# Language tower: spectral frame encoder, local attention and routed LSTM experts

A Trainium2 kernel in raw Bass, and a series of changes to it. Each change is traced through the code, then its result is given.

The kernel runs 16 steps of 512 tokens on five engine streams that are ordered only by hand-written semaphores. A prologue encodes STEPS * NFR = 144 frames: the tensor engine multiplies the DFT matrix by one-hot samples in six chunks of 384 columns, the scalar engine squares, the vector engine adds, and a square root and a projection follow. The result goes through `enc_dram` into the rows of `table` from ENC0 on, beside the token embedding. Each step then walks 32 slots, one LSTM gate of one of eight experts per slot, while `front` computes embedding, attention and routing of the next step in the same slots. Early buffers share bytes with later ones (`onehot64` with `qbd`, `mag` with `vz`, several with `tmp`), so waits on counts such as `s_dft` and `s_enc` also guard reuse.

## The inputs

The reference program's inputs, by name, type and shape:

~~~text
x: int32 [16, 512]
L0_tok_emb_table: float32 [16, 89]
L0_tok_proj_w: float32 [528, 39]
L0_tok_proj_b: float32 [39]
L0_attn_W_qkv: float32 [128, 384]
L0_attn_b_qkv: float32 [384]
L0_attn_W_out: float32 [128, 128]
L0_attn_b_out: float32 [128]
L0_ffn_router_w: float32 [128, 8]
L0_ffn_router_b: float32 [8]
L0_ffn_Wi: float32 [8, 128, 512]
L0_ffn_Wh: float32 [8, 128, 512]
L0_ffn_b: float32 [8, 512]
L0_ffn_Wo: float32 [8, 128, 128]
L0_ffn_bo: float32 [8, 128]
~~~

## The kernel

This version passes the check below. Parts that the changes do not touch are left out, as marked.

~~~python
import concourse.bass as bass
from concourse import mybir
from contextlib import ExitStack
def lm_tower_kernel(nc, x_ids, frame_ids, emb_table, proj_w, proj_b, w_qkv, b_qkv, w_out, b_out,
                    router_w, router_b, wi, wh, b_lstm, wo, bo,
                    dft, vocab_col, vocab_rows, frame_rows, ident_dram, head_ones, band, parity, expert_m8, out):
    f32, f16, bf16, i32 = mybir.dt.float32, mybir.dt.float16, mybir.dt.bfloat16, mybir.dt.int32
    ALU = mybir.AluOpType
    ACT = mybir.ActivationFunctionType
    X = mybir.AxisListType.X
    P = 128
    STEPS, SEQ = x_ids.shape
    VOCAB, D_EMB = 16, 89
    D = w_out.shape[0]
    D_ENC = D - D_EMB
    NFFT, NFREQ = dft.shape[0], dft.shape[2]
    NFR = SEQ // NFFT + 1
    HEADS, DH = 8, 16
    NW = 64
    TF = SEQ - NW
    CH = TF // NW
    PAD = 8
    QB = 16
    KB = QB + 2 * PAD
    NBLK = TF // QB
    HB = NBLK // 2
    E = wi.shape[0]
    K = 2
    TILES = SEQ // P
    EPS = 1e-5
    W_SCALE, V_SCALE = 2.0 ** 6, 2.0 ** 8
    UNSCALE = 1.0 / (W_SCALE * V_SCALE)
    I, F, G, O = 0, 1, 2, 3
    ORDER = (I, G, F, O)
    HI, LO = 0, 1
    NG = 4
    Q_SCALE = 2.0 ** 4
    SP_AT = dict(ids=0, qbd=6, vz=8, rows=28)
    PE_AT = dict(emb=1, xT=3, qkv=4, summary=7, window=8, feature=14, values=18, proj=20, x2T=22,
                 logits=23, maskT=27, bias=29)
    ACT_AT = dict(h=1, xn=2, xT=3, qkv=4, split=5, summary=9, window=11, pr_hi=15, feature=16, xn2=21, x2T=22,
                  choice=25, maskT=27)
    DVE_AT = dict(onehot=0, moments=1, pw=5, q_lo=5, kv_lo=6, v_win=7, w_max=8, s_max=9, s_sub=10, w_sum=11,
                  w_out=12, s_sum=13, s_norm=14, f_max=15, p_lo=16, p_T=16, f_sum=17, f_part=18, attn=19,
                  moments2=20, x_lo=23, choice1=24, choice2=25, weights=26, bias=30)
    MASKS_AT = 29
    XM_AT = 30
    ENC0 = 32
    ctx = ExitStack()
    with ctx:
        def sb(name, shape, dt=f32):
            return ctx.enter_context(nc.sbuf_tensor(name, shape, dt))
        def pb(name, shape, dt=f32):
            return ctx.enter_context(nc.psum_tensor(name, shape, dt))
        def sem(name):
            return ctx.enter_context(nc.semaphore(name))
# ... lines 57 to 60 left out
        C = sb("C", [P, E, K * SEQ])
# ... lines 62 to 123 left out
        band_sb = sb("band_sb", [P, KB], f32)
        bandb = sb("bandb", [P, KB], bf16)
        par_sb = sb("par_sb", [P, 2])
        m8_sb = sb("m8_sb", [P, E])
        vcol = sb("vcol", [VOCAB, 1])
        mhalf = sb("mhalf", [P, TILES])
        mones = sb("mones", [P, TILES])
        gates = pb("gates", [P, 2, K * SEQ])
        yp = pb("yp", [P, TILES, D])
        FB = pb("FB", [P, SEQ])
        FA = pb("FA", [P, 2, SEQ])
        stage = C[:, :, :]
        wi_st, wh_st = stage[:, 0:4, :], stage[:, 4:8, :]
        wo_st = xm[:, 0, :, :, :].rearrange("p k v t -> p (k v t)").bitcast(f32)
        NBJ = STEPS * NFR
        fid = tmp[0:NFFT, 1, 0:NBJ].bitcast(i32)
        onehot64 = qbd[0:NFFT, 0:VOCAB * NBJ]
        mag = vz[0:NFREQ, 0:VOCAB * NBJ]
        dft_sb = tmp[0:NFFT, 2, 0:2 * NFREQ]
        vrow = tmp[0:NFFT, 2, 128:128 + VOCAB]
        pw_sb = tmp[0:NFREQ, 3, 0:VOCAB * D_ENC]
        pbias = tmp[0:1, 4, 0:D_ENC]
        encA = tmp[:, 4, 128:128 + D_ENC]
        encB = tmp[0:NBJ - P, 4, 256:256 + D_ENC]
        SC = 384
        NSC = VOCAB * NBJ // SC
        sq = tmp[0:NFREQ, 0:2, 0:SC]
        enc_dram = nc.dram_tensor("enc_scratch", (NBJ, D_ENC), f32, kind="Internal").ap()
        mask_dram = nc.dram_tensor("mask_scratch", (STEPS, K * E, SEQ), f16, kind="Internal").ap()
        s_wi_load = sem("s_wi_load")
        s_wh_load = sem("s_wh_load")
        s_wo_load = sem("s_wo_load")
        s_const = sem("s_const")
        s_stft_in = sem("s_stft_in")
        s_zero = sem("s_zero")
        s_whi = sem("s_whi")
        s_wlo = sem("s_wlo")
        s_prep = sem("s_prep")
        s_oh64 = sem("s_oh64")
        s_dft = sem("s_dft")
        s_sq = sem("s_sq")
        s_msq = sem("s_msq")
        s_mag = sem("s_mag")
        s_enc = sem("s_enc")
        s_enc_sb = sem("s_enc_sb")
        s_enc_out = sem("s_enc_out")
        s_czero = sem("s_czero")
        s_mask_in = [sem("s_mask_in0"), sem("s_mask_in1")]
        s_xm = sem("s_xm")
        s_gate = sem("s_gate")
        s_tanh = sem("s_tanh")
        s_u = sem("s_u")
        s_v = sem("s_v")
        s_c = sem("s_c")
        s_tc = sem("s_tc")
        s_h = sem("s_h")
        s_hhi = sem("s_hhi")
        s_hlo = sem("s_hlo")
        s_y = sem("s_y")
# ... lines 183 to 188 left out
        S = {n: sem("f_" + n) for n in names.split()}
        def is_zero(b):
            return isinstance(b, int) and b == 0
        def is_one(b):
            return isinstance(b, int) and b == 1
        def run_steps(eng, step):
            step(0, 0, True, False)
            with eng.Fori(0, (STEPS - 2) // 2) as pair:
                step(pair * 2 + 1, 1, False, False)
                step(pair * 2 + 2, 0, False, False)
            step(STEPS - 1, (STEPS - 1) % 2, False, True)
        def row(ap):
            return ap.rearrange("(a n) -> a n", a=1)
        consts = [
            (wqkv_sb[:, :], w_qkv), (bqkv_sb[:, :], b_qkv), (wout_sb[:, :], w_out),
            (rw_sb[:, :], router_w), (rb_sb[:, :], row(router_b).to_broadcast([P, E])), (bo_sb[:, :], bo),
            (bout_sb[:, :], row(b_out)), (ident[:, :], ident_dram), (hones[:, :], head_ones), (band_sb[:, :], band),
            (par_sb[:, :], parity), (m8_sb[:, :], expert_m8), (vcol[:, :], vocab_col),
            (bias_sb[:, :, :], b_lstm),
            (rows[0:ENC0 + NFR, :], frame_rows), (table[0:ENC0 + NFR, :], emb_table),
        ]
        block = ctx.enter_context(nc.Block())
        @block.sync
        def _(sp):
            def load(dst, src, s):
                sp.dma_start(dst, src).then_inc(s, 16)
            load(fid, frame_ids, s_stft_in)
            load(dft_sb, dft.rearrange("n c f -> n (c f)"), s_stft_in)
            load(vrow, vocab_rows, s_stft_in)
            load(pw_sb.rearrange("f (v o) -> f v o", v=VOCAB), proj_w.rearrange("(f v) o -> f v o", v=VOCAB), s_stft_in)
            load(pbias, proj_b.rearrange("(a n) -> a n", a=1), s_stft_in)
            for dst, src in consts:
                load(dst, src, s_const)
            load(wi_st.rearrange("p a (b n) -> p (a b) n", b=2), wi.rearrange("e i n -> i e n"), s_wi_load)
            load(wh_st.rearrange("p a (b n) -> p (a b) n", b=2), wh.rearrange("e i n -> i e n"), s_wh_load)
            load(wo_st.rearrange("p (e n) -> p e n", e=E), wo.rearrange("e i n -> i e n"), s_wo_load)
            sp.wait_ge(s_enc_sb, 2)
            load(enc_dram[0:P, :], encA, s_enc_out)
            load(enc_dram[P:NBJ, :], encB, s_enc_out)
            sp.wait_ge(s_enc_out, 32)
            def front(t, b):
                if t == SP_AT["ids"]:
                    sp_ids(b)
                if t == SP_AT["qbd"]:
                    sp.wait_ge(S["qlo"], b + 1)
                    if not is_zero(b):
                        sp.wait_ge(S["S"], b)
                    for h in range(HEADS):
                        load(qbd[DH * h:DH * h + DH, h * TF:(h + 1) * TF], qperm[DH * h:DH * h + DH, :], S["qbd"])
                if t == SP_AT["vz"]:
                    sp.wait_ge(S["vwin"], b + 1)
                    if not is_zero(b):
                        sp.wait_ge(S["O"], b)
                    for g in range(4):
                        load(vz[32 * g:32 * g + 32, g * KB * NBLK:(g + 1) * KB * NBLK], vwin[32 * g:32 * g + 32, :], S["vz"])
                if t == SP_AT["rows"]:
                    sp.wait_ge(S["mrow"], b + 1)
                    sp.wait_ge(s_enc_out, 32)
                    load(mask_dram[bass.ds(b, 1), :, :].rearrange("a r t -> (a r) t"), mrow[:, :], S["mout"])
            def sp_ids(b):
                if not is_zero(b):
                    sp.wait_ge(S["onehot"], b)
                    sp.wait_ge(S["emb"], b)
                sp.wait_ge(s_enc_out, 32)
                load(ids[:, :], x_ids[bass.ds(b, 1), :].to_broadcast([VOCAB, SEQ]), S["ids"])
                load(table[ENC0:ENC0 + NFR, D_EMB:D],
                     enc_dram.rearrange("(b j) o -> b j o", j=NFR)[bass.ds(b, 1), :, :].rearrange("a j o -> (a j) o"),
                     S["enc"])
            def mask_in(s, e):
                if e == 0:
                    sp.wait_ge(S["mout"], (s + 1) * 16)
                if e >= 2 or not is_zero(s):
                    sp.wait_ge(s_xm, s * E + e - 1)
                sp.wait_ge(s_enc_out, 32)
                src = mask_dram[bass.ds(s, 1), :, :].rearrange("a (k e) t -> (a k) e t", k=K)[:, e, :]
                sp.dma_start(masks[:, e % 2, :, :], src.rearrange("(a k) t -> a k t", a=1)
                             .to_broadcast([P, K, SEQ])).then_inc(s_mask_in[e % 2], 16)
            def store(s, par):
                sp.wait_ge(s_yadd, (s + 1) * (K * E))
                sp.wait_ge(s_enc_out, 32)
                sp.dma_start(out[bass.ds(s, 1), :, :].rearrange("a (t p) d -> p (a t) d", p=P),
                             h2[:, par, :, :]).then_inc(s_out, 16)
            def step(s, par, first, last):
                for t in range(NG * E):
                    e, g = t // NG, t % NG
                    if t == 8 and not first:
                        store(s - 1, 1 - par)
                    if not last:
                        front(t, s + 1)
                    if g == 1 and e < E - 2:
                        mask_in(s, e + 2)
                    if t in (MASKS_AT, MASKS_AT + 1) and not last:
                        mask_in(s + 1, t - MASKS_AT)
            for t in range(NG * E):
                front(t, 0)
            mask_in(0, 0)
            mask_in(0, 1)
            run_steps(sp, step)
            store(STEPS - 1, (STEPS - 1) % 2)
            sp.wait_ge(s_out, 16 * STEPS)
        @block.tensor
        def _(pe):
            mm = nc.tensor.matmul
            pe.wait_ge(s_stft_in, 80)
            pe.wait_ge(s_oh64, 1)
            for c in range(NSC):
                if c >= 2:
                    pe.wait_ge(s_sq, 2 * (c - 1))
                for r in range(2):
                    mm(gates[0:NFREQ, c % 2, r * SEQ:r * SEQ + SC], dft_sb[:, r * NFREQ:(r + 1) * NFREQ],
                       onehot64[:, c * SC:(c + 1) * SC], start=True, stop=True).then_inc(s_dft, 1)
            pe.wait_ge(s_mag, 1)
            pe.wait_ge(s_prep, 1)
            for r, (c0, n) in enumerate(((0, P), (P, NBJ - P))):
                dst = (FA[0:n, r, 0:D_ENC])
                for v in range(VOCAB):
                    mm(dst, mag[:, v * NBJ + c0:v * NBJ + c0 + n], pw_sb[:, v * D_ENC:(v + 1) * D_ENC],
                       start=(v == 0), stop=False)
                mm(dst, ones1[0:1, 0:n], pbias, start=False, stop=True).then_inc(s_enc, 1)
            def front(t, b):
                b1 = b + 1
                if t == PE_AT["emb"]:
                    pe.wait_ge(S["onehot"], b1)
                    pe.wait_ge(S["enc"], 16 * b1)
                    for i in range(TILES):
                        last = mm(FB[:, i * D:(i + 1) * D], rows[:, i * P:(i + 1) * P], table[:, :],
                                  start=True, stop=True)
                    last.then_inc(S["emb"], 1)
                if t == PE_AT["xT"]:
                    pe.wait_ge(S["xn"], b1)
                    pe.wait_ge(S["hsb"], b1)
                    for i in range(TILES):
                        last = nc.tensor.transpose(FB[:, i * P:(i + 1) * P], xn[:, i, :], ident[:, :])
                    last.then_inc(S["xnTp"], 1)
                if t == PE_AT["qkv"]:
                    pe.wait_ge(S["xnT"], b1)
                    for j, dst, s in ((0, FA[:, 0, :], "qp"), (1, FA[:, 1, :], "kp"), (2, FB[:, :], "vp")):
                        mm(dst, wqkv_sb[:, j * D:(j + 1) * D], xnT[:, :], start=True, stop=True).then_inc(S[s], 1)
                if t == PE_AT["summary"]:
                    pe.wait_ge(S["pw"], b1)
                    pe.wait_ge(S["v"], b1)
                    mm(FB[:, :], hones[:, :], prod[:, :], start=True, stop=True).then_inc(S["sw"], 1)
                if t == PE_AT["window"]:
                    pe.wait_ge(S["qbd"], 128 * b1)
                    pe.wait_ge(S["klo"], b1)
                    for r in range(2):
# ... lines 335 to 344 left out
                if t == PE_AT["feature"]:
                    pe.wait_ge(S["pf"], b1)
                    mm(FB[:, 0:TF], hones[:, :], prod[:, 0:TF], start=True, stop=True).then_inc(S["sf"], 1)
                if t == PE_AT["values"]:
                    pe.wait_ge(S["prT"], b1)
# ... lines 350 to 405 left out
            def unit_y(s, e, k, yfirst):
                pe.wait_ge(s_hlo, s * E + e + 1)
                if not yfirst:
                    pe.wait_ge(s_yadd, s * (E * K) + e * K + k)
                for i in range(TILES):
                    tok = slice(k * SEQ + i * P, k * SEQ + (i + 1) * P)
                    mm(yp[:, i, :], Hs[:, e, HI, tok], wo_sb[:, e, HI, :], start=True, stop=False)
                    mm(yp[:, i, :], Hs[:, e, HI, tok], wo_sb[:, e, LO, :], start=False, stop=False)
                    last = mm(yp[:, i, :], Hs[:, e, LO, tok], wo_sb[:, e, HI, :], start=False, stop=True)
                last.then_inc(s_y, 1)
            def step(s, par, first, last):
                for t in range(NG * E):
                    e, g = t // NG, t % NG
                    unit_gate(s, e, g, first)
                    if g in (1, 3):
                        if e >= 2:
                            unit_y(s, e - 2, g // 2, first and e == 2 and g == 1)
                        elif not first:
                            unit_y(s - 1, e - 2 + E, g // 2, False)
                    if not last:
                        front(t, s + 1)
            pe.wait_ge(s_const, 16 * len(consts))
            pe.wait_ge(s_zero, 1)
            pe.wait_ge(s_prep, 4)
            for t in range(NG * E):
                front(t, 0)
            pe.wait_ge(s_wlo, 8)
            run_steps(pe, step)
            for e in (E - 2, E - 1):
                for k in range(K):
                    unit_y(STEPS - 1, e, k, False)
        @block.scalar
        def _(act):
            A = nc.scalar.activation
            for c in range(NSC):
                act.wait_ge(s_dft, 2 * c + 2)
                if c >= 1:
                    act.wait_ge(s_msq, c)
                for r in range(2):
                    A(sq[:, r, :], gates[0:NFREQ, c % 2, r * SEQ:r * SEQ + SC], ACT.Square).then_inc(s_sq, 1)
            act.wait_ge(s_msq, NSC)
            A(mag, mag, ACT.Sqrt).then_inc(s_mag, 1)
            def front(t, b):
                b1 = b + 1
                if t == ACT_AT["h"]:
                    act.wait_ge(S["emb"], b1)
                    if not is_zero(b):
                        act.wait_ge(S["h2"], b)
                    A(h_sb[:, :, :].rearrange("p t d -> p (t d)"), FB[:, :], ACT.Copy).then_inc(S["hsb"], 1)
                for at, ready, src, dst in (("xn", "nmr", lambda i: h_sb[:, i, :], "xn"),
                                            ("xn2", "nmr2", lambda i: h2[:, par_of(b), i, :], "xn2")):
                    if t == ACT_AT[at]:
                        act.wait_ge(S[ready], b1)
                        if at == "xn":
                            act.wait_ge(S["hsb"], b1)
                        for i in range(TILES):
                            last = A(xn[:, i, :], src(i), ACT.Identity, bias=nmr[:, i:i + 1], scale=rstd[:, i:i + 1])
                        last.then_inc(S[dst], 1)
                if t == ACT_AT["xT"]:
                    act.wait_ge(S["xnTp"], b1)
                    A(xnT[:, :], FB[:, :], ACT.Copy).then_inc(S["xnT"], 1)
                if t == ACT_AT["qkv"]:
                    act.wait_ge(s_prep, 4)
                    act.wait_ge(S["qp"], b1)
                    if not is_zero(b):
                        act.wait_ge(S["S"], b)
                    A(qT[:, :], FA[:, 0, :], ACT.Identity, bias=bqkv_sb[:, 0:1], scale=DH ** -0.5).then_inc(S["q"], 1)
                    act.wait_ge(S["q"], b1)
                    if not is_zero(b):
                        act.wait_ge(S["bp"], b)
                    A(qp16[:, :, HI].rearrange("p (q j) -> p j q", j=NBLK),
                      qT[:, NW:SEQ].rearrange("p (j q) -> p j q", j=NBLK), ACT.Copy, scale=Q_SCALE).then_inc(S["qhi"], 1)
                    act.wait_ge(S["kp"], b1)
                    A(kw[:, :], FA[:, 1, 0:NW], ACT.Identity, bias=bqkv_sb[:, 1:2])
                    A(kf[:, PAD:PAD + TF], FA[:, 1, NW:SEQ], ACT.Identity, bias=bqkv_sb[:, 1:2]).then_inc(S["k"], 1)
                    act.wait_ge(S["vp"], b1)
                    A(vw[:, :], FB[:, 0:NW], ACT.Identity, bias=bqkv_sb[:, 2:3])
                    A(vf[:, PAD:PAD + TF], FB[:, NW:SEQ], ACT.Identity, bias=bqkv_sb[:, 2:3]).then_inc(S["v"], 1)
                if t == ACT_AT["split"]:
                    if not is_zero(b):
                        act.wait_ge(S["mout"], 16 * b)
                    act.wait_ge(S["k"], b1)
                    A(khl[:, HI, :], kf[:, :], ACT.Copy, scale=Q_SCALE).then_inc(S["khi"], 1)
                    act.wait_ge(S["v"], b1)
                    A(vp16[:, :, HI], vf[:, :], ACT.Copy, scale=Q_SCALE).then_inc(S["vhi"], 1)
                if t == ACT_AT["summary"]:
                    act.wait_ge(S["dw"], b1)
                    A(ew[:, :], prod[:, :], ACT.Exp).then_inc(S["ew"], 1)
                if t == ACT_AT["window"]:
                    act.wait_ge(S["dS"], b1)
                    A(pr[:, :], pr[:, :], ACT.Exp, scale=1.0 / (Q_SCALE * Q_SCALE)).then_inc(S["eS"], 1)
                if t == ACT_AT["pr_hi"]:
                    act.wait_ge(S["pn"], b1)
                    A(pr16[:, :, HI], vwin[:, :], ACT.Copy, scale=V_SCALE).then_inc(S["phi"], 1)
                if t == ACT_AT["feature"]:
                    act.wait_ge(S["df"], b1)
                    A(ew[:, 0:TF], prod[:, 0:TF], ACT.Exp).then_inc(S["ef"], 1)
                if t == ACT_AT["x2T"]:
                    act.wait_ge(S["x2p"], b1)
                    A(x32[:, :], FB[:, :], ACT.Copy).then_inc(S["x32"], 1)
                    A(xs[:, par_of(b), HI, :], FB[:, :], ACT.Copy, scale=V_SCALE).then_inc(S["xhi"], 1)
                if t == ACT_AT["choice"]:
                    act.wait_ge(S["dd"], b1)
                    A(m4[:, 6, :], m4[:, 5, :], ACT.Exp).then_inc(S["ed"], 1)
                if t == ACT_AT["maskT"]:
                    act.wait_ge(S["mwp"], b1)
                    if not is_zero(b):
                        act.wait_ge(S["mout"], 16 * b)
                    A(mrow[:, :], FB[0:K * E, :], ACT.Copy).then_inc(S["mrow"], 1)
                    A(wT[:, :], FA[0:E, 1, :], ACT.Copy).then_inc(S["wT"], 1)
            def gate_tanh(s, e, g, first):
                gate = ORDER[g]
                act.wait_ge(s_gate, s * (E * NG) + e * NG + g + 1)
                if not (first and e == 0):
                    if gate == O:
                        act.wait_ge(s_hlo, s * E + e)
                    else:
                        act.wait_ge(s_c, s * E + e)
                A(tmp[:, gate, :], gates[:, g % 2, :], ACT.Tanh, bias=bias_sb[:, e, gate:gate + 1],
                  scale=UNSCALE).then_inc(s_tanh, 1)
            def cell_tanh(s, e):
                act.wait_ge(s_c, s * E + e + 1)
                A(tmp[:, 4, :], C[:, e, :], ACT.Tanh, scale=0.5).then_inc(s_tc, 1)
            def split_hi(s, e):
                act.wait_ge(s_h, s * E + e + 1)
                A(Hs[:, e, HI, :], tmp[:, O, :], ACT.Copy, scale=V_SCALE).then_inc(s_hhi, 1)
            def step(s, par, first, last):
                for t in range(NG * E):
                    e, g = t // NG, t % NG
                    gate_tanh(s, e, g, first)
                    if g == 0 and e:
                        split_hi(s, e - 1)
                    elif g == 0 and not first:
                        split_hi(s - 1, E - 1)
                    if g == 3:
                        cell_tanh(s, e)
                    if not last:
                        front(t, s + 1)
            par_of = lambda b: PAR[0]
            PAR = [0]
            def split_w_hi(src, dst, f, s_load):
                    act.wait_ge(s_load, 16)
                    v = src.rearrange("p a (b n) -> p (a b) n", b=2)
                    for c0, c1, half in ((0, 2, 0.5), (2, 3, 1.0), (3, 4, 0.5)):
                        A(dst[:, :, HI, c0 * P:c1 * P], v[:, :, c0 * P:c1 * P], ACT.Copy,
                          scale=W_SCALE * f * half).then_inc(s_whi, 1)
            split_w_hi(wi_st, wi_sb, 1.0, s_wi_load)
            act.wait_ge(s_enc, 2)
            A(encA, FA[:, 0, 0:D_ENC], ACT.Copy).then_inc(s_enc_sb, 1)
            A(encB, FA[0:NBJ - P, 1, 0:D_ENC], ACT.Copy).then_inc(s_enc_sb, 1)
            act.wait_ge(s_const, 16 * len(consts))
            split_w_hi(wh_st, wh_sb, 0.5, s_wh_load)
            act.wait_ge(s_wo_load, 16)
            A(wo_sb[:, :, HI, :], wo_st.rearrange("p (e n) -> p e n", e=E), ACT.Copy,
              scale=W_SCALE * 0.5).then_inc(s_whi, 1)
            for t in range(NG * E):
                front(t, 0)
            def step_p(s, par, first, last):
                PAR[0] = 1 - par
                step(s, par, first, last)
            run_steps(act, step_p)
            split_hi(STEPS - 1, E - 1)
        @block.vector
        def _(dve):
            V = nc.vector
            TT, TS, STT = V.tensor_tensor, V.tensor_scalar, V.scalar_tensor_tensor
            dve.wait_ge(s_stft_in, 80)
            TT(onehot64.rearrange("p (v n) -> p v n", v=VOCAB),
               fid.rearrange("p (a n) -> p a n", a=1).to_broadcast([NFFT, VOCAB, NBJ]),
               vrow.rearrange("p (v a) -> p v a", a=1).to_broadcast([NFFT, VOCAB, NBJ]), ALU.is_equal).then_inc(s_oh64, 1)
            V.memset(ones1[:, :], 1.0).then_inc(s_prep, 1)
            dve.wait_ge(s_const, 16 * len(consts))
            V.tensor_copy(identb[:, :], ident[:, :]).then_inc(s_prep, 1)
            V.tensor_copy(bandb[:, :], band_sb[:, :]).then_inc(s_prep, 1)
            TS(bqkv_sb[:, 0:1], bqkv_sb[:, 0:1], DH ** -0.5, None, ALU.mult)
            TS(bias_sb[:, :, I:F + 1], bias_sb[:, :, I:F + 1], 0.5, None, ALU.mult)
            TS(bias_sb[:, :, O:O + 1], bias_sb[:, :, O:O + 1], 0.5, None, ALU.mult).then_inc(s_prep, 1)
            for c in range(NSC):
                dve.wait_ge(s_sq, 2 * c + 2)
                TT(mag[:, c * SC:(c + 1) * SC], sq[:, 0, :], sq[:, 1, :], ALU.add).then_inc(s_msq, 1)
            def split_w_lo(a, b):
                parts = [(src.rearrange("p a (b n) -> p (a b) n", b=2)[:, :, c0 * P:c1 * P],
                          dst[:, :, :, c0 * P:c1 * P], W_SCALE * f * half)
                         for src, dst, f in ((wi_st, wi_sb, 1.0), (wh_st, wh_sb, 0.5))
                         for c0, c1, half in ((0, 2, 0.5), (2, 3, 1.0), (3, 4, 0.5))]
                parts.append((wo_st.rearrange("p (e n) -> p e n", e=E), wo_sb[:, :, :, :], W_SCALE * 0.5))
                for n, (src, dst, scale) in list(enumerate(parts))[a:b]:
                    dve.wait_ge(s_whi, n + 1)
                    STT(out=dst[:, :, LO, :], in0=src, scalar=scale, in1=dst[:, :, HI, :],
                        op0=ALU.mult, op1=ALU.subtract).then_inc(s_wlo, 1)
            def wait(name, n):
                dve.wait_ge(S[name], n)
            def norm_stats(src, names):
                for i in range(TILES):
                    last = V.bn_stats(stats[:, i, :], src(i))
                last.then_inc(S[names[0]], 1)
                return last
            def c3(ap, n):
                return ap.rearrange("p (n c) -> p n c", n=n)
            def bc(ap, n, c):
                return ap.rearrange("p (n a) -> p n a", a=1).to_broadcast([P, n, c])
            def front(t, b, q):
                b1 = b + 1
                if t == DVE_AT["onehot"]:
                    wait("ids", 16 * b1)
                    if not is_zero(b):
                        wait("emb", b)
                    TS(rows[0:VOCAB, :], ids[:, :], vcol[:, 0:1], None, ALU.is_equal).then_inc(S["onehot"], 1)
                if t == DVE_AT["moments"]:
                    wait("hsb", b1)
# ... lines 616 to 623 left out
                if t == DVE_AT["pw"]:
# ... lines 625 to 627 left out
                    TT(p3[:, :, 0], qT[:, 0:NW], kw[:, :], ALU.mult)
                    TT(p3[:, :, 1:CH + 1], bc(qT[:, 0:NW], NW, CH), c3(kf[:, PAD:PAD + TF], NW), ALU.mult).then_inc(S["pw"], 1)
                if t == DVE_AT["q_lo"]:
                    wait("qhi", b1)
                    STT(out=qp16[:, :, LO].rearrange("p (q j) -> p j q", j=NBLK),
                        in0=qT[:, NW:SEQ].rearrange("p (j q) -> p j q", j=NBLK), scalar=Q_SCALE,
                        in1=qp16[:, :, HI].rearrange("p (q j) -> p j q", j=NBLK),
                        op0=ALU.mult, op1=ALU.subtract).then_inc(S["qlo"], 1)
                if t == DVE_AT["kv_lo"]:
                    wait("khi", b1)
                    STT(out=khl[:, LO, :], in0=kf[:, :], scalar=Q_SCALE, in1=khl[:, HI, :],
                        op0=ALU.mult, op1=ALU.subtract).then_inc(S["klo"], 1)
                    wait("vhi", b1)
                    STT(out=vp16[:, :, LO], in0=vf[:, :], scalar=Q_SCALE, in1=vp16[:, :, HI],
                        op0=ALU.mult, op1=ALU.subtract).then_inc(S["vlo"], 1)
                if t == DVE_AT["v_win"]:
                    if not is_zero(b):
# ... lines 645 to 648 left out
                if t == DVE_AT["w_max"]:
# ... lines 650 to 652 left out
                    wait("mw", b1)
                    TT(c3(prod[:, :], NW), s3, bc(red[:, :], NW, CH + 1), ALU.subtract).then_inc(S["dw"], 1)
                if t == DVE_AT["w_sum"]:
                    wait("ew", b1)
# ... lines 657 to 661 left out
                    TT(p3[:, :, 0], e3[:, :, 0], vw[:, :], ALU.mult)
                    TT(p3[:, :, 1:CH + 1], e3[:, :, 1:CH + 1], c3(vf[:, PAD:PAD + TF], NW), ALU.mult).then_inc(S["ow"], 1)
                if t == DVE_AT["w_out"]:
                    wait("ow", b1)
# ... lines 666 to 668 left out
                    wait("iw", b1)
                    TT(oW[:, :], red3[:, :], red2[:, :], ALU.mult).then_inc(S["ow_c"], 1)
                    wait("ow_c", b1)
                    TT(c3(prod[:, 0:TF], NW), c3(qT[:, NW:SEQ], NW), bc(oW[:, :], NW, CH), ALU.mult).then_inc(S["pf"], 1)
                if t == DVE_AT["s_max"]:
                    wait("S", b1)
                    s4 = FA[:, :, 0:HB * KB].rearrange("p r (j k) -> p r j k", k=KB)
                    V.tensor_reduce(wred[:, 0, :].rearrange("p (r j) -> p r j", r=2), s4, axis=X, op=ALU.max).then_inc(S["mS"], 1)
                if t == DVE_AT["s_sub"]:
                    wait("mS", b1)
                    s4 = FA[:, :, 0:HB * KB].rearrange("p r (j k) -> p r j k", k=KB)
                    TT(pr[:, :].rearrange("p (r j k) -> p r j k", r=2, k=KB), s4,
                       wred[:, 0, :].rearrange("p (r j a) -> p r j a", r=2, a=1).to_broadcast([P, 2, HB, KB]),
                       ALU.subtract).then_inc(S["dS"], 1)
                if t == DVE_AT["f_max"]:
                    wait("sf", b1)
                    s3 = c3(FB[:, 0:TF], NW)
                    V.tensor_reduce(red[:, :], s3, axis=X, op=ALU.max).then_inc(S["mf"], 1)
                    wait("mf", b1)
                    TT(c3(prod[:, 0:TF], NW), s3, bc(red[:, :], NW, CH), ALU.subtract).then_inc(S["df"], 1)
                if t == DVE_AT["s_sum"]:
                    wait("eS", b1)
# ... lines 691 to 749 left out
                M = lambda i: m4[:, i, :]
# ... lines 751 to 780 left out
                if t == DVE_AT["weights"]:
# ... lines 782 to 793 left out
                    wait("wb", b1)
                    TT(mw[:, :, :], IX, IX2, ALU.add).then_inc(S["mwc"], 1)
                    TS(wy[:, q, :, 0, :], IX, UNSCALE, None, ALU.mult)
                    TS(wy[:, q, :, 1, :], IX2, UNSCALE, None, ALU.mult).then_inc(S["wys"], 1)
                if t == DVE_AT["bias"]:
                    wait("bp", b1)
                    flat = h2[:, q, :, :].rearrange("p t d -> p (t d)")
                    TT(flat, flat, FA[:, 0, :], ALU.add).then_inc(S["h2b"], 1)
            def masked_input(s, e, par, xfirst):
                dve.wait_ge(s_mask_in[e % 2], s * (16 * E // 2) + 16 * (e // 2 + 1))
                if e == 0:
                    dve.wait_ge(S["xlo"], s + 1)
                if not xfirst:
                    dve.wait_ge(s_gate, s * (E * NG) + (e - 1) * NG)
                xv = xs[:, par, :, :].rearrange("p (a v) t -> p a v t", a=1).to_broadcast([P, K, 2, SEQ])
                mv_ = masks[:, e % 2, :, :].rearrange("p k (a t) -> p k a t", a=1).to_broadcast([P, K, 2, SEQ])
                TT(xm[:, e % 2, :, :, :], xv, mv_, ALU.mult).then_inc(s_xm, 1)
            def hidden(s, e):
                dve.wait_ge(s_tc, s * E + e + 1)
                dve.wait_ge(s_tanh, s * (E * NG) + e * NG + 4)
                STT(out=tmp[:, O, :], in0=tmp[:, O, :], scalar=1.0, in1=tmp[:, 4, :],
                    op0=ALU.add, op1=ALU.mult).then_inc(s_h, 1)
            def hidden_lo(s, e):
                dve.wait_ge(s_hhi, s * E + e + 1)
                STT(out=Hs[:, e, LO, :], in0=tmp[:, O, :], scalar=V_SCALE, in1=Hs[:, e, HI, :],
                    op0=ALU.mult, op1=ALU.subtract).then_inc(s_hlo, 1)
            def input_part(s, e, first):
                dve.wait_ge(s_tanh, s * (E * NG) + e * NG + 2)
                if first:
                    STT(out=C[:, e, :], in0=tmp[:, I, :], scalar=1.0, in1=tmp[:, G, :],
                        op0=ALU.add, op1=ALU.mult).then_inc(s_c, 1)
                    return
                STT(out=tmp[:, I, :], in0=tmp[:, I, :], scalar=1.0, in1=tmp[:, G, :],
                    op0=ALU.add, op1=ALU.mult).then_inc(s_u, 1)
            def cell(s, e):
                dve.wait_ge(s_tanh, s * (E * NG) + e * NG + 3)
                STT(out=tmp[:, F, :], in0=tmp[:, F, :], scalar=1.0, in1=C[:, e, :],
                    op0=ALU.add, op1=ALU.mult).then_inc(s_v, 1)
                dve.wait_ge(s_v, s * E + e - E + 1)
                dve.wait_ge(s_u, s * E + e - E + 1)
                STT(out=C[:, e, :], in0=tmp[:, F, :], scalar=0.5, in1=tmp[:, I, :],
                    op0=ALU.mult, op1=ALU.add).then_inc(s_c, 1)
            def add_y(s, e, k, par):
                y1 = s * (E * K) + e * K + k
                dve.wait_ge(s_y, y1 + 1)
                if e == 0 and k == 0:
                    dve.wait_ge(S["h2b"], s + 1)
                else:
                    dve.wait_ge(s_yadd, y1)
                for i in range(TILES):
                    last = STT(out=h2[:, par, i, :], in0=yp[:, i, :], scalar=wy[:, par, i, k, e:e + 1],
                               in1=h2[:, par, i, :], op0=ALU.mult, op1=ALU.add)
                last.then_inc(s_yadd, 1)
            def step(s, par, first, last):
                for t in range(NG * E):
# ... lines 849 to 875 left out
                    if g == 2 and not first:
                        cell(s, e)
            dve.wait_ge(s_zero, 1)
            for t in range(NG * E):
                front(t, 0, 0)
# ... lines 881 to 884 left out
                if t == DVE_AT["moments2"]:
                    split_w_lo(6, 7)
                    dve.wait_ge(s_wlo, 7)
                    V.memset(Hs[:, 0, 0, 0:2], 0.0).then_inc(s_wlo, 1)
            masked_input(0, 0, 0, True)
# ... lines 890 to 892 left out
            add_y(STEPS - 1, E - 3, 1, (STEPS - 1) % 2)
            for e in (E - 2, E - 1):
                for k in range(K):
                    add_y(STEPS - 1, e, k, (STEPS - 1) % 2)
        @block.gpsimd
        def _(pool):
            G_ = nc.gpsimd
            G_.memset(kf[:, 0:PAD], 0.0)
            G_.memset(kf[:, PAD + TF:], 0.0)
            G_.memset(vf[:, 0:PAD], 0.0)
            G_.memset(vf[:, PAD + TF:], 0.0)
            G_.memset(mhalf[:, :], -0.5)
            G_.memset(mones[:, :], -1.0)
            pool.wait_ge(s_dft, 2 * NSC)
            G_.memset(qbd[:, :], 0.0)
            pool.wait_ge(s_enc, 2)
            G_.memset(vz[:, :], 0.0).then_inc(s_zero, 1)
            def front(t, b):
                b1 = b + 1
                for at, ve, rs, mr, nm in (("moments", "veps", "rstd", "mr", "nmr"),
                                           ("moments2", "veps2", "rstd2", "mr2", "nmr2")):
                    if t == DVE_AT[at]:
                        pool.wait_ge(S[ve], b1)
                        G_.tensor_tensor(rstd[:, :], veps[:, :], mhalf[:, :], ALU.pow).then_inc(S[rs], 1)
                        pool.wait_ge(S[rs], b1)
                        G_.tensor_tensor(nmr[:, :], mv[:, :, 0], rstd[:, :], ALU.mult).then_inc(S[mr], 1)
                        pool.wait_ge(S[mr], b1)
                        G_.tensor_tensor(nmr[:, :], nmr[:, :], mones[:, :], ALU.mult).then_inc(S[nm], 1)
            def step(s, par, first, last):
                if not last:
                    for t in range(NG * E):
                        front(t, s + 1)
            pool.wait_ge(s_zero, 1)
            for t in range(NG * E):
                front(t, 0)
            run_steps(pool, step)
def kernel(**inputs):
# ... lines 930 to 934 left out
    STEPS, SEQ = ids.shape
    NFFT, VOCAB, ENC0, D_EMB, D = 64, 16, 32, 89, 128
    NFR, NFREQ, P, DH, PAD, QB, E = SEQ // NFFT + 1, NFFT // 2 + 1, 128, 16, 8, 16, 8
# ... lines 938 to 952 left out
    data = {
# ... lines 954 to 962 left out
        "vocab_rows": np.tile(np.arange(VOCAB, dtype=np.float32), (NFFT, 1)),
# ... lines 964 to 968 left out
        "expert_m8": np.tile(np.arange(E, dtype=np.float32) - E, (P, 1)),
# ... lines 970 to 972 left out
    for name, a in data.items():
        a = np.ascontiguousarray(a)
        arrays["in_" + name] = a
        args.append(nc.dram_tensor("in_" + name, a.shape, mb.dt.from_np(a.dtype), kind="ExternalInput").ap())
    args.append(nc.dram_tensor("out_dram", (STEPS, SEQ, D), mb.dt.float32, kind="ExternalOutput").ap())
# ... lines 978 to 981 left out
~~~

## The check

Each version is built for the chip and then run in the instruction-level simulator with its race detector on. The run must end, and the outputs must be finite and agree with the reference within bounds. A version can fail by a data race (a PSUM bank conflict among them), a semaphore race, a deadlock, NaN or inf, wrong values, a read of memory that it has not written, or a refusal by the build. The simulator fills memory that was never written with NaN and refuses most reads of bytes that still belong to an earlier tile.

## Change 1, to the kernel above

~~~diff
--- before.py
+++ after.py
@@ -136,10 +136,11 @@
         wi_st, wh_st = stage[:, 0:4, :], stage[:, 4:8, :]
         wo_st = xm[:, 0, :, :, :].rearrange("p k v t -> p (k v t)").bitcast(f32)
         NBJ = STEPS * NFR
-        fid = tmp[0:NFFT, 1, 0:NBJ].bitcast(i32)
-        onehot64 = qbd[0:NFFT, 0:VOCAB * NBJ]
+        fid = tmp[0:NFFT, 2, 512:512 + NBJ].bitcast(i32)
+        onehot64 = qbd[0:NFFT, 0:VOCAB * NBJ // 2].bitcast(f16)
         mag = vz[0:NFREQ, 0:VOCAB * NBJ]
         dft_sb = tmp[0:NFFT, 2, 0:2 * NFREQ]
+        dft16 = tmp[0:NFFT, 2, 256:256 + 2 * NFREQ].bitcast(f16).rearrange("n (v f) -> n v f", v=2)
         vrow = tmp[0:NFFT, 2, 128:128 + VOCAB]
         pw_sb = tmp[0:NFREQ, 3, 0:VOCAB * D_ENC]
         pbias = tmp[0:1, 4, 0:D_ENC]
@@ -160,6 +161,8 @@
         s_wlo = sem("s_wlo")
         s_prep = sem("s_prep")
         s_oh64 = sem("s_oh64")
+        s_dft_hi = sem("s_dft_hi")
+        s_dft_lo = sem("s_dft_lo")
         s_dft = sem("s_dft")
         s_sq = sem("s_sq")
         s_msq = sem("s_msq")
@@ -290,13 +293,17 @@
         def _(pe):
             mm = nc.tensor.matmul
             pe.wait_ge(s_stft_in, 80)
-            pe.wait_ge(s_oh64, 1)
+            pe.wait_ge(s_dft_lo, 1)
             for c in range(NSC):
                 if c >= 2:
                     pe.wait_ge(s_sq, 2 * (c - 1))
+                if c % 2 == 0:
+                    pe.wait_ge(s_oh64, c // 2 + 1)
                 for r in range(2):
-                    mm(gates[0:NFREQ, c % 2, r * SEQ:r * SEQ + SC], dft_sb[:, r * NFREQ:(r + 1) * NFREQ],
-                       onehot64[:, c * SC:(c + 1) * SC], start=True, stop=True).then_inc(s_dft, 1)
+                    for v in (HI, LO):
+                        last = mm(gates[0:NFREQ, c % 2, r * SEQ:r * SEQ + SC], dft16[:, v, r * NFREQ:(r + 1) * NFREQ],
+                                  onehot64[:, c * SC:(c + 1) * SC], start=(v == HI), stop=(v == LO))
+                    last.then_inc(s_dft, 1)
             pe.wait_ge(s_mag, 1)
             pe.wait_ge(s_prep, 1)
             for r, (c0, n) in enumerate(((0, P), (P, NBJ - P))):
@@ -437,12 +444,15 @@
         @block.scalar
         def _(act):
             A = nc.scalar.activation
+            act.wait_ge(s_stft_in, 80)
+            A(dft16[:, HI, :], dft_sb, ACT.Copy, scale=V_SCALE).then_inc(s_dft_hi, 1)
             for c in range(NSC):
                 act.wait_ge(s_dft, 2 * c + 2)
                 if c >= 1:
                     act.wait_ge(s_msq, c)
                 for r in range(2):
-                    A(sq[:, r, :], gates[0:NFREQ, c % 2, r * SEQ:r * SEQ + SC], ACT.Square).then_inc(s_sq, 1)
+                    A(sq[:, r, :], gates[0:NFREQ, c % 2, r * SEQ:r * SEQ + SC], ACT.Square,
+                      scale=1.0 / V_SCALE).then_inc(s_sq, 1)
             act.wait_ge(s_msq, NSC)
             A(mag, mag, ACT.Sqrt).then_inc(s_mag, 1)
             def front(t, b):
@@ -570,9 +580,17 @@
             V = nc.vector
             TT, TS, STT = V.tensor_tensor, V.tensor_scalar, V.scalar_tensor_tensor
             dve.wait_ge(s_stft_in, 80)
-            TT(onehot64.rearrange("p (v n) -> p v n", v=VOCAB),
-               fid.rearrange("p (a n) -> p a n", a=1).to_broadcast([NFFT, VOCAB, NBJ]),
-               vrow.rearrange("p (v a) -> p v a", a=1).to_broadcast([NFFT, VOCAB, NBJ]), ALU.is_equal).then_inc(s_oh64, 1)
+            NV = VOCAB // 3 + 1
+            for v0 in range(0, VOCAB, NV):
+                v1 = min(VOCAB, v0 + NV)
+                TT(onehot64[:, v0 * NBJ:v1 * NBJ].rearrange("p (v n) -> p v n", n=NBJ),
+                   fid.rearrange("p (a n) -> p a n", a=1).to_broadcast([NFFT, v1 - v0, NBJ]),
+                   vrow[:, v0:v1].rearrange("p (v a) -> p v a", a=1).to_broadcast([NFFT, v1 - v0, NBJ]),
+                   ALU.is_equal).then_inc(s_oh64, 1)
+                if v0 == 0:
+                    dve.wait_ge(s_dft_hi, 1)
+                    STT(out=dft16[:, LO, :], in0=dft_sb, scalar=V_SCALE, in1=dft16[:, HI, :],
+                        op0=ALU.mult, op1=ALU.subtract).then_inc(s_dft_lo, 1)
             V.memset(ones1[:, :], 1.0).then_inc(s_prep, 1)
             dve.wait_ge(s_const, 16 * len(consts))
             V.tensor_copy(identb[:, :], ident[:, :]).then_inc(s_prep, 1)
~~~

The change stores the DFT matrix as a scaled f16 high/low pair in `dft16`, makes `onehot64` f16 and builds it in pieces, moves `fid`, and undoes the scale in the Square activation. Two things are to be checked: whether every `onehot64` column a matmul reads lies in a piece its `s_oh64` wait covers, and whether `fid` stays clear of `sq`, `dft16` and `vrow` until the last piece is built.

`NV = VOCAB // 3 + 1` is 6, so the vector engine builds `onehot64` in pieces of 6, 6 and 4 values of v. With NBJ = 144 they end at columns 864, 1728 and 2304, and each increments `s_oh64` once. `pe.wait_ge(s_oh64, c // 2 + 1)` stands at c = 0, 2 and 4 and asks for 1, 2 and 3. Chunks 0 and 1 read up to column 768, chunks 2 and 3 up to 1536, chunks 4 and 5 up to 2304, so every column read is covered.

`sq` lies in planes 0 and 1 of `tmp`. In plane 2, `dft_sb` has columns 0 to 65, `vrow` 128 to 143, `dft16` 256 to 321 and `fid` 512 to 655. A Square may run beside a later piece without touching `fid`. `gate_tanh` writes plane 2 only after the scalar engine has passed `s_dft` at 12, whose matmuls followed the third piece.

Only the LO matmul increments `s_dft`, still 2 per chunk. The matmuls wait for `s_dft_lo`, which follows `s_dft_hi`, and `scale=1.0 / V_SCALE` removes the factor 256.

Verdict: it passes the check.

Result: the version passed the check.

## Change 2, on top of change 1

~~~diff
--- before.py
+++ after.py
@@ -143,7 +143,8 @@
         dft16 = tmp[0:NFFT, 2, 256:256 + 2 * NFREQ].bitcast(f16).rearrange("n (v f) -> n v f", v=2)
         vrow = tmp[0:NFFT, 2, 128:128 + VOCAB]
         pw_sb = tmp[0:NFREQ, 3, 0:VOCAB * D_ENC]
-        pbias = tmp[0:1, 4, 0:D_ENC]
+        pbias = tmp[0:D_ENC, 4, 0:1]
+        encT = tmp[0:D_ENC, 4, 512:512 + NBJ]
         encA = tmp[:, 4, 128:128 + D_ENC]
         encB = tmp[0:NBJ - P, 4, 256:256 + D_ENC]
         SC = 384
@@ -167,6 +168,8 @@
         s_sq = sem("s_sq")
         s_msq = sem("s_msq")
         s_mag = sem("s_mag")
+        s_encT = sem("s_encT")
+        s_encT_sb = sem("s_encT_sb")
         s_enc = sem("s_enc")
         s_enc_sb = sem("s_enc_sb")
         s_enc_out = sem("s_enc_out")
@@ -219,7 +222,7 @@
             load(dft_sb, dft.rearrange("n c f -> n (c f)"), s_stft_in)
             load(vrow, vocab_rows, s_stft_in)
             load(pw_sb.rearrange("f (v o) -> f v o", v=VOCAB), proj_w.rearrange("(f v) o -> f v o", v=VOCAB), s_stft_in)
-            load(pbias, proj_b.rearrange("(a n) -> a n", a=1), s_stft_in)
+            load(pbias, proj_b.rearrange("(n a) -> n a", a=1), s_stft_in)
             for dst, src in consts:
                 load(dst, src, s_const)
             load(wi_st.rearrange("p a (b n) -> p (a b) n", b=2), wi.rearrange("e i n -> i e n"), s_wi_load)
@@ -305,13 +308,15 @@
                                   onehot64[:, c * SC:(c + 1) * SC], start=(v == HI), stop=(v == LO))
                     last.then_inc(s_dft, 1)
             pe.wait_ge(s_mag, 1)
-            pe.wait_ge(s_prep, 1)
-            for r, (c0, n) in enumerate(((0, P), (P, NBJ - P))):
-                dst = (FA[0:n, r, 0:D_ENC])
-                for v in range(VOCAB):
-                    mm(dst, mag[:, v * NBJ + c0:v * NBJ + c0 + n], pw_sb[:, v * D_ENC:(v + 1) * D_ENC],
-                       start=(v == 0), stop=False)
-                mm(dst, ones1[0:1, 0:n], pbias, start=False, stop=True).then_inc(s_enc, 1)
+            for v in range(VOCAB):
+                last = mm(FA[0:D_ENC, 0, 0:NBJ], pw_sb[:, v * D_ENC:(v + 1) * D_ENC], mag[:, v * NBJ:(v + 1) * NBJ],
+                          start=(v == 0), stop=(v == VOCAB - 1))
+            last.then_inc(s_encT, 1)
+            pe.wait_ge(s_const, 16 * len(consts))
+            pe.wait_ge(s_encT_sb, 1)
+            for (c0, n, at) in ((0, P, 0), (P, NBJ - P, 64)):
+                last = nc.tensor.transpose(FA[0:n, 1, at:at + D_ENC], encT[:, c0:c0 + n], ident[0:D_ENC, 0:D_ENC])
+            last.then_inc(s_enc, 1)
             def front(t, b):
                 b1 = b + 1
                 if t == PE_AT["emb"]:
@@ -560,9 +565,11 @@
                         A(dst[:, :, HI, c0 * P:c1 * P], v[:, :, c0 * P:c1 * P], ACT.Copy,
                           scale=W_SCALE * f * half).then_inc(s_whi, 1)
             split_w_hi(wi_st, wi_sb, 1.0, s_wi_load)
-            act.wait_ge(s_enc, 2)
-            A(encA, FA[:, 0, 0:D_ENC], ACT.Copy).then_inc(s_enc_sb, 1)
-            A(encB, FA[0:NBJ - P, 1, 0:D_ENC], ACT.Copy).then_inc(s_enc_sb, 1)
+            act.wait_ge(s_encT, 1)
+            A(encT, FA[0:D_ENC, 0, 0:NBJ], ACT.Identity, bias=pbias).then_inc(s_encT_sb, 1)
+            act.wait_ge(s_enc, 1)
+            A(encA, FA[:, 1, 0:D_ENC], ACT.Copy).then_inc(s_enc_sb, 1)
+            A(encB, FA[0:NBJ - P, 1, 64:64 + D_ENC], ACT.Copy).then_inc(s_enc_sb, 1)
             act.wait_ge(s_const, 16 * len(consts))
             split_w_hi(wh_st, wh_sb, 0.5, s_wh_load)
             act.wait_ge(s_wo_load, 16)
@@ -923,7 +930,7 @@
             G_.memset(mones[:, :], -1.0)
             pool.wait_ge(s_dft, 2 * NSC)
             G_.memset(qbd[:, :], 0.0)
-            pool.wait_ge(s_enc, 2)
+            pool.wait_ge(s_enc, 1)
             G_.memset(vz[:, :], 0.0).then_inc(s_zero, 1)
             def front(t, b):
                 b1 = b + 1
~~~

The change computes the encoder projection transposed into `FA`, adds the bias while copying to `encT`, and transposes back on the tensor engine before `encA` and `encB` are copied. Two things are to be checked: whether the waits on `s_encT`, `s_encT_sb`, `s_const` and `s_enc` order every producer before its reader without a cycle, and whether `pbias`, `encT`, `encA` and `encB` occupy disjoint bytes of `tmp`.

Sixteen matmuls sum into `FA[0:D_ENC, 0, 0:NBJ]` and the last increments `s_encT`. The scalar engine waits for it, writes `encT` and increments `s_encT_sb`. The tensor engine waits for that, and for `s_const` at 16 * 16 = 256, which covers `ident`. Its two transposes fill columns 0 to 38 and 64 to 102 of the second bank of `FA`. Only the second increments `s_enc`; the Trainium skill's TensorE page says that matmuls complete in program order, so 1 means that both landed and that `mag` is no longer read when the pool engine zeroes `vz`. The loads behind `s_const` and `s_wi_load` are issued before `sp.wait_ge(s_enc_sb, 2)`, so no wait closes a circle.

All four buffers lie in plane 4 of `tmp`. `pbias` takes column 0, `encA` 128 to 166, `encB` 256 to 294 and `encT` 512 to 655, which are disjoint. `pbias` is one of the five loads behind `act.wait_ge(s_stft_in, 80)`, and its partition n holds the bias of row n of `FA`.

Verdict: it passes the check.

Result: the version passed the check.

## Change 3, on top of change 1

~~~diff
--- before.py
+++ after.py
@@ -451,8 +451,7 @@
                 if c >= 1:
                     act.wait_ge(s_msq, c)
                 for r in range(2):
-                    A(sq[:, r, :], gates[0:NFREQ, c % 2, r * SEQ:r * SEQ + SC], ACT.Square,
-                      scale=1.0 / V_SCALE).then_inc(s_sq, 1)
+                    A(sq[:, r, :], gates[0:NFREQ, c % 2, r * SEQ:r * SEQ + SC], ACT.Square).then_inc(s_sq, 1)
             act.wait_ge(s_msq, NSC)
             A(mag, mag, ACT.Sqrt).then_inc(s_mag, 1)
             def front(t, b):
~~~

The change drops `scale=1.0 / V_SCALE` from the Square activation that writes `sq` from `gates`, leaving `dft16` as it is. Two things are to be checked: whether the factor `V_SCALE` carried by `dft16` is removed somewhere before `mag` is used, and whether `encA` and `encB` reach `table` at the magnitude the reference uses, with `pbias` in proportion.

`dft16[:, HI, :]` is `dft_sb` times V_SCALE = 256, rounded to f16, and the LO half is `dft_sb` times 256 less the HI half. Both matmuls accumulate into the same `gates` columns against a one-hot of 0 and 1, so `gates` holds 256 times the DFT sums. The Square now squares that value as it is, which gives 65536 times the power. The vector engine adds the two squares, and `A(mag, mag, ACT.Sqrt)` returns 256 times the magnitude. No instruction between `gates` and the projection divides.

`pw_sb` and `pbias` are loaded from `proj_w` and `proj_b` unscaled. `FA` thus receives 256 times the projection plus one times the bias, out of proportion. `encA` and `encB` are plain copies of it, and they go through `enc_dram` into `table[ENC0:ENC0 + NFR, D_EMB:D]`. That is 39 of the 128 columns of `h_sb`. The other 89 are unscaled, and one `rstd` and one `nmr` per token, applied to all columns, cannot undo a factor on 39 of them. Every wait is still met, so the kernel ends with finite, wrong values.

Verdict: it gives wrong values.

Result: the version gave wrong values.

~~~text
output 0 (16, 512, 128): relative error 7.012e+01 (under 2e-2 is asked for); farthest at (7, 398, 97): 519.5076904296875 for 3.69753360748291
~~~

## Change 4, to the kernel above

~~~diff
--- before.py
+++ after.py
@@ -442,7 +442,8 @@
                 if c >= 1:
                     act.wait_ge(s_msq, c)
                 for r in range(2):
-                    A(sq[:, r, :], gates[0:NFREQ, c % 2, r * SEQ:r * SEQ + SC], ACT.Square).then_inc(s_sq, 1)
+                    A(sq[:, r, :], gates[0:NFREQ, c % 2, r * SEQ:r * SEQ + SC], ACT.Square,
+                      scale=1.0 / V_SCALE).then_inc(s_sq, 1)
             act.wait_ge(s_msq, NSC)
             A(mag, mag, ACT.Sqrt).then_inc(s_mag, 1)
             def front(t, b):
~~~

The change adds `scale=1.0 / V_SCALE` to the Square activation that writes `sq` from `gates`, while the matmuls still read `dft_sb` directly. Two things are to be checked: whether the values in `gates` carry a factor `V_SCALE` for this scale to remove, and whether `mag` enters the projection with `pw_sb` and `pbias` at the magnitude the reference uses.

The matmuls that fill `gates` take `dft_sb[:, r * NFREQ:(r + 1) * NFREQ]` as stationary operand. `dft_sb` is the f32 matrix as `load(dft_sb, dft.rearrange("n c f -> n (c f)"), s_stft_in)` brought it in, and `onehot64` holds 0 and 1. `gates` therefore holds the plain DFT sums, and no instruction before the Square multiplies by V_SCALE. With `scale=1.0 / V_SCALE` the activation squares one 256th of each sum, so `sq` is 65536 times too small.

The vector engine adds the two halves and `A(mag, mag, ACT.Sqrt)` takes the root, which leaves `mag` 256 times too small. `pw_sb` holds `proj_w` and `pbias` holds `proj_b`, both unscaled, and `pbias` enters once through `ones1`. `FA` gets one 256th of the projection plus the whole bias, and `encA` and `encB` copy that without a scale. Through `enc_dram` it becomes 39 of the 128 columns of `table` in the frame rows, while the 89 embedding columns of `h_sb` keep the right size, so the tokens nearly lose their spectral term. Counts and buffers are untouched; only the values are wrong.

Verdict: it gives wrong values.

Result: the version gave wrong values.

~~~text
output 0 (16, 512, 128): relative error 1.271e+00 (under 2e-2 is asked for); farthest at (13, 250, 96): -2.106947660446167 for 3.885908603668213
~~~
